# A change to a kernel

A Trainium2 kernel in raw Bass. Each change is traced through the code before it is run; then its result is given, and at the end why.

## The inputs

From the reference program:

~~~python
kernel_name = 'mk_decoder_postln_d1_seqx_r4_4ed880'
~~~

The reference program's inputs, by name, type and shape:

~~~text
x: float32 [4, 512, 512]
ctx_2048: float32 [4, 512, 512]
L0_attn_Wqkv: float32 [512, 1536]
L0_attn_bqkv: float32 [1536]
L0_attn_Wo: float32 [512, 512]
L0_attn_bo: float32 [512]
L0_xattn_w: float32 [512]
L0_xattn_u: float32 [512]
L0_ffn_gate_w: int32 [2048, 512]
L0_ffn_gate_scale: float32 [2048]
L0_ffn_up_w: int32 [2048, 512]
L0_ffn_up_scale: float32 [2048]
L0_ffn_down_w: int32 [512, 2048]
L0_ffn_down_scale: float32 [512]
~~~

## The kernel

This version passes the check below. Parts that the changes do not touch are left out, as marked.

~~~python
from contextlib import ExitStack
import concourse.bass as bass
from concourse import mybir
ALU = mybir.AluOpType
ACT = mybir.ActivationFunctionType
F32 = mybir.dt.float32
F16 = mybir.dt.float16
BF16 = mybir.dt.bfloat16
B, S, D, NH, HD, I = 4, 512, 512, 16, 32, 2048
P = 128
T = S // P
NG = B * T
NHG = 4 * NG
IT = I // P
WS = 64.0
SC = 1.0 / (float(HD) ** 0.5 * WS * WS)
EPS = 1e-5
EOFF = {0: 0, 1: 128, 2: 384, 3: 768}
TRI = ((2,), (1, 3), (0,))
TOFF = {0: 0, 1: 512, 3: 896, 2: 1024}
TBASE = {0: 1024, 1: 512, 2: 0}
CHUNKS = ((0, 128), (512, 640), (1024, 1536), (128, 512), (640, 1024))
SBANK, TBANK, GBANK = (0, 1, 2), (3, 4), (5, 6, 7)
CONSTS = ("ident", "mask", "cnt", "clip", "lt", "bv")
CONSTS2 = ("bo", "wc", "uc", "gs", "us")
X2IT, YTIT = (10, 11, 12, 13), (6, 7, 8, 9)
PVS, WKVS = 2, ((2, 6), (2, 15), (3, 4), (3, 10))
VCUT, WCUT, WCUT2 = 12, 3, 12
QOFF, V0, V1, U0, U1, U2, W0, W1, W2, W3 = 11, 2, 11, 3, 4, 13, 3, 12, 0, 6
EARLY, E0, YTS, ZPS, WOS, X2S = 4, 6, 2, 2, 4, 6
XLOAD, XSPLIT = (14, 15, 18, 19), (1, 2, 5, 6)
NSLOT, SP2, HOLD = (3, 1, 1, 1), 3, 11
class Timetable:
    def __init__(self):
        self.order, self.slot, self.held_back, self.place = [], 0, [], {}
        self.bank, self.before, self.unfinished = {}, {}, set()
        self.owner = {k: None for k in range(8)}
        self.turns = {k: 0 for k in range(8)}
        self.n_units = 0
    def add(self, *piece):
        self.place[piece] = len(self.order)
        self.order.append(piece)
    def late(self, slots, task):
        self.held_back.append((self.slot + slots, task))
        self.held_back.sort(key=lambda x: x[0])
    def tick(self):
        self.slot += 1
        while self.held_back and self.held_back[0][0] <= self.slot:
            self.held_back.pop(0)[1]()
    def flush(self, until=None):
        while self.held_back and until not in self.place:
            self.held_back.pop(0)[1]()
    def unit(self, *piece, pool=GBANK):
        def emptied(k):
            last = self.owner[k]
            never = (2 if last in self.unfinished else 1) << 30
            return (self.place.get(EMPTIED[last[0]](*last[1:]), never) if last else -1, self.turns[k])
        k = min(pool, key=emptied)
        if self.owner[k]:
            self.flush(EMPTIED[self.owner[k][0]](*self.owner[k][1:]))
        self.n_units += 1
        self.turns[k] = self.n_units
        self.bank[piece], self.before[piece], self.owner[k] = k, self.owner[k], piece
        return k
EMPTIED = {
    "qk": lambda n, kind: ("low", n, kind),
    "v": lambda b, t: ("vtake", b, t),
    "later": lambda b: ("suf", b),
    "pv": lambda n: ("t2", n),
    "sv": lambda n: ("t1", n),
    "spread": lambda n, which: ("t3", n) if which else ("eb", n),
    "wo": lambda b, t: ("r1", b, t),
    "x1t": lambda b, c: ("ek", b, c),
# ... lines 74 to 81 left out
def timetable():
    tt = Timetable()
    add, late, tick = tt.add, tt.late, tt.tick
    def qk_units(n):
        def part(kind, p):
            if p == 0:
                tt.unit("qk", n, kind)
                tt.unfinished.add(("qk", n, kind))
            add("qk", n, kind, p)
            if p == 2:
                tt.unfinished.discard(("qk", n, kind))
                late(1, lambda: add("high", n, kind))
                late(2, lambda: low(kind))
        def low(kind):
            add("low", n, kind)
            add("put", n, kind)
            if kind == "k":
                late(0, lambda: add("stack", n))
        return [lambda kind=kind, p=p: part(kind, p) for kind in "qk" for p in range(3)]
    def v_units(b):
        def part(t, p):
            if p == 0:
                tt.unit("v", b, t)
                tt.unfinished.add(("v", b, t))
            add("v", b, t, p)
            if p == 2:
                tt.unfinished.discard(("v", b, t))
                late(1, lambda: add("vtake", b, t))
                if t == T - 1:
                    late(4, later)
        def later():
            tt.unit("later", b)
            add("later", b)
            late(1, lambda: add("suf", b))
        return [lambda t=t, p=p: part(t, p) for t in range(T) for p in range(3)]
    def wo_units(b):
        def part(t, p):
            if p == 0:
                tt.flush(("ol", 4 * b + 3))
                tt.unit("wo", b, t)
                tt.unfinished.add(("wo", b, t))
            add("wo", b, t, p)
            if p == 2:
                tt.unfinished.discard(("wo", b, t))
                late(1, lambda: residual(t))
        def residual(t):
            add("r1", b, t)
            if t == T - 1:
                add("rstd", 0, b, 0, T)
                late(1, lambda: add("norm", 0, b, 0, T))
        return [lambda t=t, p=p: part(t, p) for t in range(T) for p in range(3)]
    n_score, n_turn = [0], [0]
    def score(H, i):
        tt.unit("score", H, i, pool=SBANK[n_score[0] % 3:][:1])
        n_score[0] += 1
        add("score", H, i)
    def weigh(H, i):
        add("weigh", H, i)
        late(2, lambda: add("exp", H, i))
    def turn(H, item):
        tt.unit("turn", H, item, pool=TBANK[n_turn[0] % 2:][:1])
        n_turn[0] += 1
        add("turn", H, item)
        late(0, lambda: add("et", H, item))
    def spread(n, which):
        tt.unit("spread", n, which)
        add("spread", n, which)
        if which == 0:
            late(1, lambda: add("eb", n))
    def normed(n, hold):
        def first():
            add("t1", n)
            add("t2", n)
        tt.unfinished.discard(("pv", n))
        late(2, first)
        return lambda: (late(1, lambda: add("t3", n)), late(1 + hold, lambda: add("oh", n)),
                        late(4 + hold, lambda: add("ol", n)))
    def wkv(b, c):
        def ek():
            if b or c:
                tt.flush(("divide", *divmod(T * b + c - 1, T), T - 1))
            add("ek", b, c)
        tt.flush(("norm", 0, b, 0, T))
        tt.unit("x1t", b, c)
        add("x1t", b, c)
        late(1, ek)
        late(2, lambda: add("scan_q", b, c))
        late(3, lambda: add("scan_p", b, c))
        for k in range(T):
            late(4 + k, lambda k=k: add("divide", b, c, k))
    def yt(b, t):
        def residual():
            add("r2", b, t)
            if t == T - 1:
                add("rstd", 1, b, 0, T)
                late(1, lambda: add("norm", 1, b, 0, T))
                if b + 1 < B:
                    add("load_ct", b + 1)
        tt.flush(("divide", b, T - 1, T - 1))
        tt.unit("yt", b, t)
        add("yt", b, t)
        late(3, residual)
    def x2t(b, c):
        tt.flush(("norm", 1, b, 0, T))
        tt.unit("x2t", b, c)
        add("x2t", b, c)
        add("x2h", b, c)
        add("x2l", b, c)
    def gu_parts(b, it, pools):
        def part(p):
            name = "gate" if p < 2 else "up"
            if p % 2 == 0:
                tt.unit(name, b, it, pool=pools[p // 2])
                tt.unfinished.add((name, b, it))
            add(name, b, it, p % 2)
            if p % 2:
                tt.unfinished.discard((name, b, it))
            if p == 1:
                add("th", b, it)
                add("aa", b, it)
# ... lines 202 to 206 left out
    def gu(b, it):
        for u in gu_parts(b, it, ((0, 2), (1, 3))):
            u()
    def y(b, t):
        tt.unit("y", b, t)
        add("y", b, t)
        add("yd", b, t)
        add("r3", b, t)
        add("rstd", 2, b, t, t + 1)
        late(1, lambda: last(b, t))
    def last(b, t):
        add("norm", 2, b, t, t + 1)
        add("out", b, t)
# ... lines 220 to 225 left out
    add("scale_bqk")
    add("split_w", 2)
    for u in qk_units(0):
        u()
    tick()
    tick()
    add("split_w", 3)
    add("split_w", 4)
    for u in v_units(0):
        u()
        tick()
    for i in (3, 2, 1, 0):
        score(0, i)
        weigh(0, i)
        tick()
    extra = {}
    def at(n, slot, *piece):
        extra.setdefault((n, slot), []).append(piece)
    at(1, 1, "load_second")
    at(1, 6, "small")
    at(2, WOS, "split_wo")
    at(3, 3, "load_f", "wu")
    for b in range(B):
        at(b + 1, 3, "load_rest", b)
        at(b + 3, 8, "add_bo", b)
    for k in range(T):
        at(7, 4 * k + ZPS, "zero", "wu", k)
    for b in range(B - 1):
        m = 4 * (b + 1)
        for c, (g, slot) in enumerate(WKVS):
            at(m + g, slot, "wkv", b, c)
        if b < B - 2:
            for t in range(T):
                at(m + 4, YTS + (14 - YTS) * t // 3, "yt", b, t)
        for k in range(T):
            at(4 * b + 1 + XLOAD[k] // 16, XLOAD[k] % 16, "load_x", b + 1, k)
            at(4 * b + 2, XSPLIT[k], "split_x", b + 1, k)
    at(NG - 2, 0, "load_f", "wg")
    for k in range(T):
        at(NG - 2, X2S + 3 * k, "x2t", 0, k)
        at(NG - 1, k, "zero", "wg", k)
    at(8, 0, "load_ds")
    calls = {"wkv": wkv, "yt": yt, "x2t": x2t}
    slot_turn = ((1, 2), None, (0, 0), (0, 1))
    rest = {}
    def finish(n, slot):
        g = (n + 1) % T
        s0 = NSLOT[g]
        if slot == s0:
            tt.unit("sv", n)
            add("sv", n)
            spread(n, 0)
            rest[n] = normed(n, HOLD if g == 1 and n >= T else 0)
        if slot == s0 + SP2:
            spread(n, 1)
            rest[n]()
    for n in range(NG):
        b, g = divmod(n, T)
        qs = qk_units(n + 2) if n + 2 < NG else []
        if n == 0:
            todo = [(qk_units(1), 0, 6), (qs, 9, 16)]
        elif g == T - 1:
            vs = v_units(b + 1) if b + 1 < B else []
            todo = [(vs[:VCUT], V0, V1), (qs, V1, 16)]
            if b == B - 1:
                todo = [([u for it in range(EARLY) for u in gu_parts(0, it, (GBANK, GBANK))], E0, 16)]
        elif g == 0:
            wos = wo_units(b - 1)
# ... lines 294 to 296 left out
        elif g == 2 and b:
            todo = [(wos[WCUT2:], W2, W3), (qs, QOFF, 16)]
        else:
            todo = [(qs, QOFF, 16)]
        per = [[] for _ in range(16)]
# ... lines 302 to 304 left out
        for slot in range(16):
            h, k = divmod(slot, 4)
            H = 4 * n + h
            tick()
            if H + 1 < NHG:
                score(H + 1, 3 - k)
            if n and slot == PVS:
                tt.unit("pv", n - 1)
                tt.unfinished.add(("pv", n - 1))
                add("pv", n - 1)
            if slot_turn[k] and H >= slot_turn[k][0]:
                turn(H - slot_turn[k][0], slot_turn[k][1])
            if H + 1 < NHG:
                weigh(H + 1, 3 - k)
            if n:
                finish(n - 1, slot)
            for u in per[slot]:
                u()
            for what, *a in extra.get((n, slot), ()):
                if what in calls:
                    calls[what](*a)
                else:
                    add(what, *a)
                    if what == "split_wo":
                        add("load_ct", 0)
        add("emx", n)
        late(1, lambda n=n: add("expand", n))
    add("load_f", "wd")
    turn(NHG - 1, 2)
    tt.unit("pv", NG - 1)
    add("pv", NG - 1)
    spread(NG - 1, 0)
    tt.unit("sv", NG - 1)
    add("sv", NG - 1)
    rest[NG - 1] = normed(NG - 1, 0)
    tick()
    spread(NG - 1, 1)
    rest[NG - 1]()
    tick()
    wo3 = wo_units(B - 1)
    wk3 = [lambda c=c: wkv(B - 1, c) for c in range(T)]
    for it in range(IT):
        if it >= EARLY:
            gu(0, it)
        tick()
        if it < 4:
            for u in wo3[3 * it:3 * it + 3]:
                u()
            tick()
# ... lines 354 to 356 left out
        if 4 <= it < 12:
            add("zero", "wd", 2 * it - 8)
            add("zero", "wd", 2 * it - 7)
        if it in X2IT:
            x2t(1, X2IT.index(it))
        tick()
    for b in range(B):
        if b:
            for it in range(IT):
# ... lines 366 to 370 left out
                if b == 1 and it in YTIT:
                    yt(B - 1, YTIT.index(it))
                if b + 1 < B and it in X2IT:
                    x2t(b + 1, X2IT.index(it))
        for t in range(T):
            y(b, t)
            tick()
            tick()
    tt.flush()
    return tt
class Waiting:
    def __init__(self, e):
        self.e, self.had = e, {}
    def wait_ge(self, sem, value):
        if self.had.get(id(sem), 0) < value:
            self.had[id(sem)] = value
            self.e.wait_ge(sem, value)
def decoder_layer(nc, xT, x, ctxT, wqkv, bqk, bv, wo, bo, wcol, ucol, gateT, gsc, upT, usc, downT, dsc,
                  cmask, ccnt, clt, out):
    with ExitStack() as ctx:
        build(nc, ctx, xT, x, ctxT, wqkv, bqk, bv, wo, bo, wcol, ucol, gateT, gsc, upT, usc, downT, dsc,
              cmask, ccnt, clt, out)
def build(nc, ctx, xT, x, ctxT, wqkv, bqk, bv, wo, bo, wcol, ucol, gateT, gsc, upT, usc, downT, dsc,
          cmask, ccnt, clt, out):
    def sb(stack, name, shape, dt):
        return stack.enter_context(nc.sbuf_tensor(name, shape, dt))
    wu = sb(ctx, "wu", [P, T, I], F16)
    woh, wol = sb(ctx, "woh", [P, T, D], F16), sb(ctx, "wol", [P, T, D], F16)
    X = [sb(ctx, f"x{b}", [P, T, D], F32) for b in range(B)]
    CT = sb(ctx, "ct", [P, T, S], F32)
    EK, EK2, EKV = (sb(ctx, n, [P, S], F32) for n in ("ek", "ek2", "ekv"))
    PS, QS_ = sb(ctx, "ps", [P, S + 1], F32), sb(ctx, "qs_", [P, S + 1], F32)
    MASK, IDENT = sb(ctx, "mask", [P, S], F32), sb(ctx, "ident", [P, P], F32)
    LT = sb(ctx, "lt", [P, P + 16], F32)
    SUF = sb(ctx, "suf", [P, B, 16], F32)
    CNT, CLIP = sb(ctx, "cnt", [P, 16], F32), sb(ctx, "clip", [P, T], F32)
    BO = sb(ctx, "bo", [P, D], F32)
    DS = BO
    BQK, BV = sb(ctx, "bqk", [P, 8], F32), sb(ctx, "bv", [P, T], F32)
    WC, UC = sb(ctx, "wc", [P, T], F32), sb(ctx, "uc", [P, T], F32)
    EW, NMU, MU2 = sb(ctx, "ew", [P, T], F32), sb(ctx, "nmu", [P, T], F32), sb(ctx, "mu2", [P, T], F32)
    GS, US, GT, CC = (sb(ctx, n, [P, IT], F32) for n in ("gs", "us", "gt", "cc"))
    NT, HALF = sb(ctx, "nt", [P, 1], F32), sb(ctx, "half", [P, T], F32)
    NM, DEN, EM, D2 = (sb(ctx, n, [P, 4, 16], F32) for n in ("nm", "den", "em", "d2"))
    ST, MV = sb(ctx, "st", [P, 12, T, 6], F32), sb(ctx, "mv", [P, 12, T, 2], F32)
    VE, RS = sb(ctx, "ve", [P, 12, T], F32), sb(ctx, "rs", [P, 12, T], F32)
    with ExitStack() as a:
        wqh, wql = sb(a, "wqh", [P, T, 3 * D], F16), sb(a, "wql", [P, T, 3 * D], F16)
        QS, KS = sb(a, "qs", [P, 2, 4, S], F16), sb(a, "ks", [P, 2, 4, S], F16)
        XT = sb(a, "xt", [P, 2, S], F32)
        xh, xl = sb(a, "xh", [P, T, S], F16), sb(a, "xl", [P, T, S], F16)
        HILO = {"q": sb(a, "qhl", [P, 2, S], F16), "k": sb(a, "khl", [P, 2, S], F16)}
        VV = sb(a, "v", [P, 2, T, D], F32)
        EE = sb(a, "ee", [P, 7 * 1280], F32)
        RX, EX, EB = (sb(a, n, [P, S], F32) for n in ("rx", "ex", "eb"))
        oh, ol = sb(a, "oh", [P, T, S], F16), sb(a, "ol", [P, T, S], F16)
    with ExitStack() as f:
        wg = sb(f, "wg", [P, T, I], F16)
        TH, HF = sb(f, "th", [P, 2, S], F32), sb(f, "hf", [P, 2, S], F32)
        wd = sb(f, "wd", [P, IT, D], F16)
        x2h, x2l = sb(f, "x2h", [P, 2, T, S], F16), sb(f, "x2l", [P, 2, T, S], F16)
        HS = [(sb(f, f"hh{it}", [P, S], BF16), sb(f, f"hl{it}", [P, S], F16)) for it in range(IT)]
        sb(f, "pad1", [P, 19 * 256], F32)
        YS = sb(f, "ys", [P, 2, D], F32)
    E = [EE[:, k * 1280:(k + 1) * 1280] for k in range(3)]
    ET = [EE[:, (k + 3) * 1280:(k + 4) * 1280] for k in range(4)]
    STG = EE[:, 0:T * 3 * D].rearrange("p (k n) -> p k n", k=T)
    PSB = ctx.enter_context(nc.psum_tensor("psb", [P, 8, 512], F32))
    SCR = nc.dram_tensor("parts", (NG, 2, 2, P, S), F16).ap()
    xTk = xT.rearrange("(k p) t -> k p t", p=P)
    wk = wqkv.rearrange("(k p) n -> p k n", p=P)
    outT = out.rearrange("(b t p) d -> b t p d", p=P, t=T)
    WF = {"wu": (wu, upT), "wg": (wg, gateT), "wd": (wd, downT)}
    const_of = {"ident": (IDENT[:], cmask[:, S:S + P]), "mask": (MASK[:], cmask[:, 0:S]), "cnt": (CNT[:], ccnt[:, 0:16]),
                "clip": (CLIP[:], ccnt[:, 16:20]), "lt": (LT[:], clt), "bv": (BV[:], bv), "bo": (BO[:], bo),
                "wc": (WC[:], wcol), "uc": (UC[:], ucol), "gs": (GS[:], gsc), "us": (US[:], usc)}
    tt = timetable()
    bank, before = tt.bank, tt.before
    sems = {}
    def sem(name):
        if name not in sems:
            sems[name] = ctx.enter_context(nc.semaphore("s_" + name))
        return sems[name]
    count, done = {}, {}
    for name, *a in tt.order:
        if name in ("qk", "v", "wo", "gate", "up") and a[-1] != (1 if name in ("gate", "up") else 2):
            continue
        key = (name, a[0]) if name in ("load_f", "zero") else (name, "qk".index(a[1])) if name == "put" else name
        count[key] = count.get(key, 0) + 1
        a = a[:-1] if name in ("qk", "v", "wo", "gate", "up") else a
        done[(name, *a)] = count[key]
    def by(name, *a):
        return sem(name), done[(name, *a)]
    def by_xt(b, k):
        return sem(f"xt{k}"), 16 * (b + 1)
    def by_split_w(c, k=T - 1):
        return sem("wl"), 4 * c + k + 1
    def by_split_x(b, k):
        return sem(f"xl{k % 2}"), 2 * b + k // 2 + 1
    def by_put(n, kind):
        return sem(f"put{kind}"), 16 * (n + 1)
    def by_stack(n, kind):
        return sem(f"stack{kind}{n % 2}"), 64 * (n // 2 + 1)
    def by_norm(kind, b, t):
        return sem(f"norm{kind}"), 4 * b + t + 1
    def by_zero(name, k):
        return sem("zero_" + name), k + 1
    def by_consts():
        return sem("consts"), 16 * len(CONSTS)
    def by_consts2():
        return sem("consts2"), 16 * len(CONSTS2)
    def by_emptied(unit):
        last = before[unit]
        return by(*EMPTIED[last[0]](*last[1:])) if last else None
    def parts_of(w):
        return [(c, a0, a1) for c, (a0, a1) in enumerate(CHUNKS) if a0 <= w < a1][0]
    def staged(b, k):
        return CT[:, k, :] if b == 0 and k >= 2 else XT[:, k % 2, :]
    block = ctx.enter_context(nc.Block())
    @block.tensor
    def _(e):
        pe = Waiting(e)
        def emptied(unit):
            if before[unit]:
                pe.wait_ge(*by_emptied(unit))
        def qk(n, kind, p):
            b, g = divmod(n, T)
            c0 = (0 if kind == "q" else D) + g * P
            bk = bank["qk", n, kind]
            if p == 0:
                emptied(("qk", n, kind))
                pe.wait_ge(*by_split_w(parts_of(c0)[0]))
                for k in range(T):
# ... lines 504 to 508 left out
            if p == 2:
                mm.then_inc(sem("qk"), 1)
        def v(b, t, p):
            bk = bank["v", b, t]
# ... lines 513 to 523 left out
        def later(b):
            bk = bank["later", b]
            emptied(("later", b))
            pe.wait_ge(*by("vtake", b, T - 1))
            pe.wait_ge(*by_consts())
            for g in range(T):
                for j in range(1, T):
                    mm = e.matmul(PSB[:, bk, 4 * g:4 * g + 4], VV[:, b % 2, j, g * P:(g + 1) * P],
                                  LT[:, P + 4 * j:P + 4 * j + 4], start=(j == 1), stop=(j == T - 1))
            mm.then_inc(sem("later"), 1)
        def score(H, i):
            n, h = divmod(H, 4)
            sl, w = n % 2, P * (i + 1)
            emptied(("score", H, i))
            pe.wait_ge(*by_stack(n, "q"))
            pe.wait_ge(*by_stack(n, "k"))
            e.matmul(PSB[:, bank["score", H, i], 0:w], QS[:, sl, h, i * P:(i + 1) * P], KS[:, sl, h, 0:w],
                     start=True, stop=True).then_inc(sem("score"), 1)
        def turn(H, item):
            bk, base = bank["turn", H, item], TBASE[item]
            blocks = [(j, i) for j in TRI[item] for i in range(j, T)]
            emptied(("turn", H, item))
            pe.wait_ge(*by("exp", H, min(i for _, i in blocks)))
            pe.wait_ge(*by_consts())
            for j, i in blocks:
                o = TOFF[j] - base + (i - j) * P
                mm = e.transpose(PSB[:, bk, o:o + P], E[H % 3][:, EOFF[i] + j * P:EOFF[i] + (j + 1) * P], IDENT[:])
            mm.then_inc(sem("turn"), 1)
        def pv(n):
            b, g = divmod(n, T)
            bk = bank["pv", n]
            emptied(("pv", n))
            pe.wait_ge(*by("et", 4 * n + 3, 2))
            pe.wait_ge(*by("vtake", b, T - 1))
            for j in range(T):
                for h in range(4):
                    mm = e.matmul(PSB[32 * h:32 * h + 32, bk, j * P:S],
                                  VV[:, b % 2, j, g * P + 32 * h:g * P + 32 * h + 32],
                                  ET[h][:, TOFF[j]:TOFF[j] + (T - j) * P], start=(j == 0), stop=(j == T - 1))
            mm.then_inc(sem("pv"), 1)
        def sv(n):
            b, g = divmod(n, T)
            emptied(("sv", n))
            pe.wait_ge(*by("vtake", b, T - 1))
            pe.wait_ge(*by_consts())
            for j in range(T):
                mm = e.matmul(PSB[:, bank["sv", n], j * P:(j + 1) * P], VV[:, b % 2, j, g * P:(g + 1) * P], LT[:, 0:P],
                              start=True, stop=True)
            mm.then_inc(sem("sv"), 1)
        def spread(n, which):
            emptied(("spread", n, which))
            pe.wait_ge(sem("rx" if which else "ex"), n + 1)
            src = RX if which else EX
            for i in range(T):
                mm = e.transpose(PSB[:, bank["spread", n, which], i * P:(i + 1) * P], src[:, i * P:(i + 1) * P], IDENT[:])
            mm.then_inc(sem(f"spread{which}"), 1)
        def wo_part(b, t, p):
# ... lines 581 to 590 left out
            if p == 2:
                mm.then_inc(sem("wo"), 1)
        def flip(name, b, k, src):
            for c in range(T):
                mm = e.transpose(PSB[:, bank[name, b, k], c * P:(c + 1) * P], src(c), IDENT[:])
            mm.then_inc(sem(name), 1)
        def gate_up(name, b, it, half):
            bk, wt, s = bank[name, b, it], wg if name == "gate" else wu, b % 2
            if half == 0:
                emptied((name, b, it))
                pe.wait_ge(*by("x2h", b, T - 1))
                pe.wait_ge(*by("x2l", b, T - 1))
                pe.wait_ge(*by_zero("wg", T - 1))
                pe.wait_ge(*by_zero("wu", T - 1))
            for k in (2 * half, 2 * half + 1):
                for xt in (x2h, x2l):
# ... lines 607 to 610 left out
        def y(b, t):
            bk = bank["y", b, t]
            emptied(("y", b, t))
            pe.wait_ge(*by_zero("wd", IT - 1))
            for it in range(IT):
                pe.wait_ge(*by("hh", b, it))
                e.matmul(PSB[:, bk, :], HS[it][0][:, t * P:(t + 1) * P], wd[:, it, :], start=(it == 0), stop=False)
                pe.wait_ge(*by("hl", b, it))
                mm = e.matmul(PSB[:, bk, :], HS[it][1][:, t * P:(t + 1) * P], wd[:, it, :], start=False,
                              stop=(it == IT - 1))
            mm.then_inc(sem("y"), 1)
        for name, *a in tt.order:
# ... lines 623 to 645 left out
            elif name == "yt":
                b, t = a
                emptied(("yt", b, t))
                pe.wait_ge(sem("y2"), 4 * b + 4)
                flip("yt", b, t, lambda c: CT[:, c, t * P:(t + 1) * P])
            elif name == "x2t":
# ... lines 652 to 660 left out
    def _(e):
        act = Waiting(e)
        def split_x(b, k):
            act.wait_ge(*by_xt(b, k))
            if b:
                act.wait_ge(*by("qk", 4 * b - 1, "k"))
                act.wait_ge(*by("v", b - 1, T - 1))
            e.activation(xh[:, k, :], staged(b, k), ACT.Copy).then_inc(sem("split_x"), 1)
        def split_w(c):
            a0, a1 = CHUNKS[c]
            act.wait_ge(sem(f"w{c}"), 16)
            e.activation(wqh[:, :, a0:a1], STG[:, :, a0:a1], ACT.Copy, scale=WS).then_inc(sem("wh"), 1)
        def high(n, kind):
            col = BQK[:, T * "qk".index(kind) + n % T:T * "qk".index(kind) + n % T + 1]
            act.wait_ge(*by("qk", n, kind))
            act.wait_ge(*by("scale_bqk"))
            if n:
                act.wait_ge(*by_put(n - 1, kind))
            e.activation(HILO[kind][:, 0, :], PSB[:, bank["qk", n, kind], :], ACT.Identity,
                         bias=col).then_inc(sem("high"), 1)
        def vtake(b, t):
            act.wait_ge(*by("v", b, t))
            if b >= 2:
                act.wait_ge(*by("pv", 4 * b - 5))
                act.wait_ge(*by("sv", 4 * b - 5))
            e.activation(VV[:, b % 2, t, :], PSB[:, bank["v", b, t], :], ACT.Copy,
                         scale=1.0 / WS).then_inc(sem("vtake"), 1)
        def exp(H, i):
            n, h = divmod(H, 4)
            col, dst = 4 * h + i, E[H % 3][:, EOFF[i]:EOFF[i] + P * (i + 1)]
            act.wait_ge(*by("weigh", H, i))
            e.activation(dst, dst, ACT.Exp, bias=NM[:, n % 4, col:col + 1], scale=-1.0,
                         accum_out=DEN[:, n % 4, col:col + 1]).then_inc(sem("exp"), 1)
        def et(H, item):
            n, h = divmod(H, 4)
            base, width = TBASE[item], P * sum(T - j for j in TRI[item])
            act.wait_ge(*by("turn", H, item))
            if n:
                act.wait_ge(*by("pv", n - 1))
            else:
                act.wait_ge(*by_split_w(len(CHUNKS) - 1))
            e.activation(ET[h][:, base:base + width], PSB[:, bank["turn", H, item], 0:width],
                         ACT.Copy).then_inc(sem("et"), 1)
        def emx(n):
            act.wait_ge(*by("weigh", 4 * n + 3, 0))
            act.wait_ge(sem("nt"), 1)
            e.activation(EM[:, n % 4, :], NM[:, n % 4, :], ACT.Exp, bias=NT[:, 0:1]).then_inc(sem("emx"), 1)
        def eb(n):
            act.wait_ge(sem("spread0"), n + 1)
            if n:
                act.wait_ge(*by("ol", n - 1))
            e.activation(EB[:], PSB[:, bank["spread", n, 0], :], ACT.Copy).then_inc(sem("eb"), 1)
        def o_high(n):
            b, g = divmod(n, T)
            act.wait_ge(*by("t3", n))
            if b:
                act.wait_ge(*by("wo", b - 1, T - 1))
            e.activation(oh[:, g, :], EB[:], ACT.Identity, bias=BV[:, g:g + 1]).then_inc(sem("oh"), 1)
        def ek(b, c):
            z = T * b + c
            act.wait_ge(*by("x1t", b, c))
            act.wait_ge(sem("small"), 4)
            if z:
                act.wait_ge(sem("scan_q"), z)
                act.wait_ge(sem("ekv"), z)
            src = PSB[:, bank["x1t", b, c], :]
            e.activation(EK[:], src, ACT.Exp, bias=NMU[:, c:c + 1]).then_inc(sem("ek1"), 1)
            if z:
                act.wait_ge(sem("y2"), z)
            e.activation(EK2[:], src, ACT.Exp, bias=MU2[:, c:c + 1]).then_inc(sem("ek"), 1)
        def x2_high(b, c):
            act.wait_ge(*by("x2t", b, c))
            if b >= 2:
                act.wait_ge(*by("up", b - 2, IT - 1))
            if b == 0:
                act.wait_ge(*by("qk", NG - 1, "k"))
                act.wait_ge(*by_stack(NG - 1, "q"))
                act.wait_ge(*by_stack(NG - 1, "k"))
                act.wait_ge(*by("v", B - 1, T - 1))
            e.activation(x2h[:, b % 2, c, :], PSB[:, bank["x2t", b, c], :], ACT.Copy, scale=WS).then_inc(sem("x2h"), 1)
        def th(b, it):
            z = b * IT + it
            act.wait_ge(*by("gate", b, it))
            act.wait_ge(sem("small"), 4)
            if z >= 2:
                act.wait_ge(sem("hf"), z - 1)
            e.activation(TH[:, it % 2, :], PSB[:, bank["gate", b, it], :], ACT.Tanh,
                         scale=GT[:, it:it + 1]).then_inc(sem("th"), 1)
        def hh(b, it):
            act.wait_ge(*by("hf", b, it))
            if b:
                act.wait_ge(*by("y", b - 1, T - 1))
            elif it >= 4:
                act.wait_ge(*by("pv", NG - 1))
                act.wait_ge(*by("sv", NG - 1))
                act.wait_ge(*by("et", NHG - 1, 2))
            e.activation(HS[it][0][:], HF[:, it % 2, :], ACT.Copy).then_inc(sem("hh"), 1)
        for name, *a in tt.order:
            if name == "split_x":
                split_x(*a)
            elif name == "split_w":
# ... lines 762 to 776 left out
            elif name == "split_wo":
                act.wait_ge(sem("wo_in"), 16)
                e.activation(woh[:], CT[:], ACT.Copy, scale=WS).then_inc(sem("woh"), 1)
            elif name == "small":
                act.wait_ge(*by_consts2())
# ... lines 782 to 791 left out
    def _(e):
        dve = Waiting(e)
        def split_w(c):
            a0, a1 = CHUNKS[c]
            dve.wait_ge(sem("wh"), c + 1)
            for k in range(T):
                e.scalar_tensor_tensor(out=wql[:, k, a0:a1], in0=STG[:, k, a0:a1], scalar=WS, in1=wqh[:, k, a0:a1],
                                       op0=ALU.mult, op1=ALU.subtract).then_inc(sem("wl"), 1)
        def low(n, kind):
            col = BQK[:, T * "qk".index(kind) + n % T:T * "qk".index(kind) + n % T + 1]
            dve.wait_ge(*by("high", n, kind))
            e.scalar_tensor_tensor(out=HILO[kind][:, 1, :], in0=PSB[:, bank["qk", n, kind], :], scalar=col,
                                   in1=HILO[kind][:, 0, :], op0=ALU.add, op1=ALU.subtract).then_inc(sem("low"), 1)
        def weigh(H, i):
            n, h = divmod(H, 4)
            w, col = P * (i + 1), 4 * h + i
            dve.wait_ge(*by("score", H, i))
            dve.wait_ge(*by_consts())
            if H >= 3:
                dve.wait_ge(*by("turn", H - 3, 2))
            else:
                dve.wait_ge(*by_split_w(len(CHUNKS) - 1))
            e.tensor_tensor_reduce(E[H % 3][:, EOFF[i]:EOFF[i] + w], PSB[:, bank["score", H, i], 0:w],
                                   MASK[:, S - w:S], -SC, CLIP[:, i:i + 1], ALU.add, ALU.min,
                                   NM[:, n % 4, col:col + 1]).then_inc(sem("weigh"), 1)
        def expand(n):
            dve.wait_ge(sem("d2"), n + 1)
            e.reciprocal(D2[:, n % 4, :], D2[:, n % 4, :]).then_inc(sem("rec"), 1)
        def t1_t2(n):
            b, g = divmod(n, T)
# ... lines 822 to 824 left out
            for i in range(T):
                cut = slice(i * P, (i + 1) * P)
                op = e.scalar_tensor_tensor(out=EB[:, cut], in0=PSB[:, bank["sv", n], cut],
                                            scalar=SUF[:, b, 4 * g + i:4 * g + i + 1], in1=EB[:, cut], op0=ALU.add,
                                            op1=ALU.mult)
            op.then_inc(sem("t1"), 1)
            dve.wait_ge(*by("t1", n))
            dve.wait_ge(*by("pv", n))
            e.tensor_tensor(EB[:], PSB[:, bank["pv", n], :], EB[:], ALU.add).then_inc(sem("t2"), 1)
        def t3(n):
            dve.wait_ge(*by("t2", n))
            dve.wait_ge(sem("spread1"), n + 1)
            e.tensor_tensor(EB[:], EB[:], PSB[:, bank["spread", n, 1], :], ALU.mult).then_inc(sem("t3"), 1)
        def o_low(n):
            g = n % T
            dve.wait_ge(*by("oh", n))
            e.scalar_tensor_tensor(out=ol[:, g, :], in0=EB[:], scalar=BV[:, g:g + 1], in1=oh[:, g, :], op0=ALU.add,
                                   op1=ALU.subtract).then_inc(sem("ol"), 1)
        def stats(kind, b, t, name):
            z = 4 * kind + b
            dve.wait_ge(*by(name, b, t))
            e.bn_stats(ST[:, z, t, :], X[b][:, t, :]).then_inc(sem(f"bs{kind}"), 1)
            dve.wait_ge(sem(f"bs{kind}"), 4 * b + t + 1)
            e.bn_aggr(MV[:, z, t, :], ST[:, z, t, :]).then_inc(sem(f"ba{kind}"), 1)
        def r1(b, t):
            dve.wait_ge(*by("wo", b, t))
            dve.wait_ge(sem("xb"), 4 * b + t + 1)
            e.scalar_tensor_tensor(out=X[b][:, t, :], in0=PSB[:, bank["wo", b, t], :], scalar=1.0 / WS,
                                   in1=X[b][:, t, :], op0=ALU.mult, op1=ALU.add).then_inc(sem("r1"), 1)
            stats(0, b, t, "r1")
        def r2(b, t):
            dve.wait_ge(*by("yt", b, t))
            dve.wait_ge(*by_norm(0, b, t))
            e.tensor_tensor(X[b][:, t, :], PSB[:, bank["yt", b, t], :], X[b][:, t, :], ALU.add).then_inc(sem("r2"), 1)
            stats(1, b, t, "r2")
        def rstd(kind, b, t0, t1):
            z = 4 * kind + b
            dve.wait_ge(sem(f"ba{kind}"), 4 * b + t1)
            e.tensor_scalar(VE[:, z, t0:t1], MV[:, z, t0:t1, 1], EPS, None, ALU.add).then_inc(sem("ve"), 1)
        def norm(kind, b, t0, t1):
            z = 4 * kind + b
            dve.wait_ge(*by("rstd", kind, b, t0, t1))
            for t in range(t0, t1):
                e.tensor_scalar(X[b][:, t, :], X[b][:, t, :], MV[:, z, t, 0:1], RS[:, z, t:t + 1], ALU.subtract,
                                ALU.mult).then_inc(sem(f"norm{kind}"), 1)
        def scan_q(b, c):
            z = T * b + c
            dve.wait_ge(sem("ek1"), z + 1)
            dve.wait_ge(sem("ct"), 16 * (b + 1))
            e.tensor_tensor(EKV[:], EK[:], CT[:, c, :], ALU.mult).then_inc(sem("ekv"), 1)
            dve.wait_ge(sem("ew"), 1)
            if z:
                dve.wait_ge(sem("den"), z)
            e.tensor_tensor_scan(QS_[:, 1:S + 1], EW[:, c:c + 1].broadcast_to([P, S]), EK[:], 0.0, ALU.mult,
                                 ALU.add).then_inc(sem("scan_q"), 1)
        def scan_p(b, c):
            z = T * b + c
            dve.wait_ge(sem("ekv"), z + 1)
            if z:
                dve.wait_ge(sem("num"), z)
            e.tensor_tensor_scan(PS[:, 1:S + 1], EW[:, c:c + 1].broadcast_to([P, S]), EKV[:], 0.0, ALU.mult,
                                 ALU.add).then_inc(sem("scan_p"), 1)
        def divide(b, c, k):
            cut = slice(k * P, (k + 1) * P)
            dve.wait_ge(sem("den"), T * b + c + 1)
            e.reciprocal(EK2[:, cut], EK2[:, cut]).then_inc(sem("rcp"), 1)
        def zero(name, k):
            dst = WF[name][0]
            dve.wait_ge(sem(name + "_in"), 16)
            e.tensor_scalar(dst[:, k, :], dst[:, k, :], -128.0, None, ALU.add).then_inc(sem("zero_" + name), 1)
        def x2_low(b, c):
            s = b % 2
            dve.wait_ge(*by("x2h", b, c))
            e.scalar_tensor_tensor(out=x2l[:, s, c, :], in0=PSB[:, bank["x2t", b, c], :], scalar=WS, in1=x2h[:, s, c, :],
                                   op0=ALU.mult, op1=ALU.subtract).then_inc(sem("x2l"), 1)
        def aa(b, it):
            dve.wait_ge(*by("th", b, it))
            e.scalar_tensor_tensor(out=TH[:, it % 2, :], in0=TH[:, it % 2, :], scalar=1.0,
                                   in1=PSB[:, bank["gate", b, it], :], op0=ALU.add,
                                   op1=ALU.mult).then_inc(sem("aa"), 1)
        def hf(b, it):
            z = b * IT + it
            dve.wait_ge(*by("aa", b, it))
            dve.wait_ge(*by("up", b, it))
            if z >= 2:
                dve.wait_ge(sem("hl"), z - 1)
            e.scalar_tensor_tensor(out=HF[:, it % 2, :], in0=TH[:, it % 2, :], scalar=CC[:, it:it + 1],
                                   in1=PSB[:, bank["up", b, it], :], op0=ALU.mult, op1=ALU.mult).then_inc(sem("hf"), 1)
        def yd(b, t):
            j = b * T + t
            dve.wait_ge(*by("y", b, t))
            dve.wait_ge(*by("ol", NG - 1))
            dve.wait_ge(sem("ds"), 16)
            if j >= 2:
                dve.wait_ge(sem("r3"), j - 1)
            e.tensor_tensor(YS[:, j % 2, :], PSB[:, bank["y", b, t], :], DS[:], ALU.mult).then_inc(sem("yd"), 1)
        def r3(b, t):
            j = b * T + t
            dve.wait_ge(*by("yd", b, t))
            dve.wait_ge(*by("x2t", b, T - 1))
            e.tensor_tensor(X[b][:, t, :], YS[:, j % 2, :], X[b][:, t, :], ALU.add).then_inc(sem("r3"), 1)
            stats(2, b, t, "r3")
        for name, *a in tt.order:
            if name == "split_w":
                split_w(*a)
            elif name == "scale_bqk":
                dve.wait_ge(sem("bqk"), 16)
                e.tensor_scalar(BQK[:], BQK[:], WS, None, ALU.mult).then_inc(sem("scale_bqk"), 1)
            elif name == "low":
                low(*a)
# ... lines 935 to 947 left out
            elif name == "split_wo":
                dve.wait_ge(sem("woh"), 1)
                for k in range(T):
                    e.scalar_tensor_tensor(out=wol[:, k, :], in0=CT[:, k, :], scalar=WS, in1=woh[:, k, :], op0=ALU.mult,
                                           op1=ALU.subtract).then_inc(sem("wol"), 1)
            elif name == "small":
                dve.wait_ge(*by_consts2())
                e.tensor_scalar(NMU[:], UC[:], 0.0, -1.0, ALU.max, ALU.mult).then_inc(sem("small"), 1)
                e.tensor_scalar(MU2[:], UC[:], 0.0, None, ALU.min).then_inc(sem("small"), 1)
                e.tensor_scalar(GT[:], GS[:], 0.5 / WS, None, ALU.mult).then_inc(sem("small"), 1)
                e.scalar_tensor_tensor(out=CC[:], in0=GS[:], scalar=0.5 / (WS * WS), in1=US[:], op0=ALU.mult,
                                       op1=ALU.mult).then_inc(sem("small"), 1)
            elif name == "r1":
                r1(*a)
            elif name == "r2":
                r2(*a)
            elif name == "rstd":
                rstd(*a)
            elif name == "norm":
                norm(*a)
            elif name == "scan_q":
                scan_q(*a)
            elif name == "scan_p":
                scan_p(*a)
            elif name == "divide":
                divide(*a)
            elif name == "zero":
                zero(*a)
            elif name == "x2l":
                x2_low(*a)
            elif name == "aa":
                aa(*a)
            elif name == "hf":
                hf(*a)
            elif name == "yd":
                yd(*a)
            elif name == "r3":
                r3(*a)
    @block.gpsimd
    def _(e):
        pool = Waiting(e)
        def split_x(b, k):
            pool.wait_ge(*by("split_x", b, k))
            e.tensor_tensor(xl[:, k, :], staged(b, k), xh[:, k, :], ALU.subtract).then_inc(sem(f"xl{k % 2}"), 1)
        def emx(n):
            r = n % 4
            pool.wait_ge(*by("emx", n))
            pool.wait_ge(*by_consts())
            e.tensor_tensor(D2[:, r, :], EM[:, r, :], CNT[:], ALU.mult).then_inc(sem("d2a"), 1)
            pool.wait_ge(sem("d2a"), n + 1)
            pool.wait_ge(*by("exp", 4 * n + 3, 0))
            e.tensor_tensor(D2[:, r, :], D2[:, r, :], DEN[:, r, :], ALU.add).then_inc(sem("d2"), 1)
        def widened(src, n):
            v = src[:, n % 4, :].rearrange("p (h i) -> p i h", h=4)
            return v.unsqueeze(3).broadcast_to([P, T, 4, 32])
        def expand(n):
            pool.wait_ge(*by("emx", n))
            if n:
                pool.wait_ge(sem("spread0"), n)
            e.tensor_scalar(EX[:].rearrange("p (i h r) -> p i h r", i=T, h=4), widened(EM, n), 1.0, 0.0, ALU.mult,
                            ALU.add).then_inc(sem("ex"), 1)
            pool.wait_ge(sem("rec"), n + 1)
            if n:
                pool.wait_ge(sem("spread1"), n)
            e.tensor_scalar(RX[:].rearrange("p (i h r) -> p i h r", i=T, h=4), widened(D2, n), 1.0, 0.0, ALU.mult,
                            ALU.add).then_inc(sem("rx"), 1)
        def rstd(kind, b, t0, t1):
            z = 4 * kind + b
            pool.wait_ge(sem("ve"), done["rstd", kind, b, t0, t1])
            pool.wait_ge(sem("half"), 1)
            e.tensor_tensor(RS[:, z, t0:t1], VE[:, z, t0:t1], HALF[:, t0:t1], ALU.pow).then_inc(sem("rstd"), 1)
        def scan_q(b, c):
            z = T * b + c
            pool.wait_ge(sem("one"), z + 1)
            pool.wait_ge(sem("ekv"), z + 1)
            e.tensor_tensor(CT[:, c, :], EK2[:], CT[:, c, :], ALU.mult).then_inc(sem("c2"), 1)
            pool.wait_ge(sem("c2"), z + 1)
            pool.wait_ge(sem("scan_q"), z + 1)
            pool.wait_ge(sem("edge"), 2)
            e.tensor_tensor(EK2[:], EK2[:], QS_[:, 0:S], ALU.add).then_inc(sem("den"), 1)
        def scan_p(b, c):
            z = T * b + c
            pool.wait_ge(sem("scan_p"), z + 1)
            e.tensor_tensor(CT[:, c, :], CT[:, c, :], PS[:, 0:S], ALU.add).then_inc(sem("num"), 1)
        def divide(b, c, k):
            z = T * b + c
            if k == T - 1:
                pool.wait_ge(sem("num"), z + 1)
                pool.wait_ge(sem("rcp"), 4 * z + 4)
                e.tensor_tensor(CT[:, c, :], CT[:, c, :], EK2[:], ALU.mult).then_inc(sem("y2"), 1)
        def load_f(name):
            dst, src = WF[name]
            if name == "wg":
                pool.wait_ge(*by("qk", NG - 1, "k"))
                pool.wait_ge(*by("v", B - 1, T - 1))
            elif name == "wd":
                pool.wait_ge(*by("score", NHG - 1, 0))
            e.dma_start(dst[:], src.rearrange("(k p) n -> p k n", p=P)).then_inc(sem(name + "_in"), 16)
        def hl(b, it):
            pool.wait_ge(*by("hh", b, it))
            e.tensor_tensor(HS[it][1][:], HF[:, it % 2, :], HS[it][0][:], ALU.subtract).then_inc(sem("hl"), 1)
        e.memset(NT[:], -10000.0).then_inc(sem("nt"), 1)
        for name, *a in tt.order:
            if name == "split_x":
                split_x(*a)
            elif name == "emx":
                emx(*a)
            elif name == "expand":
                expand(*a)
            elif name == "add_bo":
                b = a[0]
                pool.wait_ge(sem(f"x{b}"), 16)
                pool.wait_ge(*by_consts2())
                for t in range(T):
                    e.tensor_tensor(X[b][:, t, :], X[b][:, t, :], BO[:], ALU.add).then_inc(sem("xb"), 1)
            elif name == "small":
                e.memset(HALF[:], -0.5).then_inc(sem("half"), 1)
                e.memset(PS[:, 0:1], 0.0).then_inc(sem("edge"), 1)
                e.memset(QS_[:, 0:1], 0.0).then_inc(sem("edge"), 1)
            elif name == "rstd":
                rstd(*a)
            elif name == "ek":
                pool.wait_ge(*by("ek", *a))
                e.memset(EK2[:, 0:1], 1.0).then_inc(sem("one"), 1)
            elif name == "scan_q":
                scan_q(*a)
            elif name == "scan_p":
                scan_p(*a)
            elif name == "divide":
                divide(*a)
            elif name == "load_f":
                load_f(*a)
            elif name == "hl":
                hl(*a)
    @block.sync
    def _(e):
        sp = Waiting(e)
        def load_x(b, k):
            if b and k >= 2:
                sp.wait_ge(*by_split_x(b, k - 2))
            elif b:
                sp.wait_ge(*by_split_x(b - 1, k if b == 1 else k + 2))
            e.dma_start(staged(b, k), xTk[k, :, b * S:(b + 1) * S]).then_inc(sem(f"xt{k}"), 16)
        def load_w(c):
            a0, a1 = CHUNKS[c]
            e.dma_start(STG[:, :, a0:a1], wk[:, :, a0:a1]).then_inc(sem(f"w{c}"), 16)
        def stack(n):
            if n >= 2:
                sp.wait_ge(*by("score", 4 * (n - 2) + 3, 0))
            for kind, dst in (("q", QS), ("k", KS)):
                sp.wait_ge(*by_put(n, kind))
                for r in range(4):
                    part = (r // 2) if kind == "q" else (r % 2)
                    e.dma_start(dst[32 * r:32 * r + 32, n % 2, :, :],
                                SCR[n, "qk".index(kind)][part].rearrange("(h p) t -> p h t",
                                                                         p=32)).then_inc(sem(f"stack{kind}{n % 2}"), 16)
        for name, *a in tt.order:
# ... lines 1105 to 1117 left out
            elif name == "put":
                n, kind = a
                sp.wait_ge(*by("low", n, kind))
                e.dma_start(SCR[n, "qk".index(kind)].rearrange("l f t -> f l t"),
                            HILO[kind][:]).then_inc(sem(f"put{kind}"), 16)
            elif name == "stack":
                stack(*a)
# ... lines 1125 to 1127 left out
            elif name == "load_second":
# ... lines 1129 to 1131 left out
                sp.wait_ge(*by_split_x(0, 3))
                e.dma_start(CT[:], wo.rearrange("(k p) n -> p k n", p=P)).then_inc(sem("wo_in"), 16)
            elif name == "load_ct":
                b = a[0]
                if b:
                    sp.wait_ge(*by("yt", b - 1, T - 1))
                else:
                    sp.wait_ge(sem("wol"), T)
                e.dma_start(CT[:], ctxT.rearrange("(c p) t -> p c t", p=P)[:, :, b * S:(b + 1) * S]).then_inc(sem("ct"), 16)
            elif name == "load_ds":
                sp.wait_ge(sem("xb"), 4 * B)
# ... lines 1143 to 1165 left out
def kernel(x, ctx_2048, L0_attn_Wqkv, L0_attn_bqkv, L0_attn_Wo, L0_attn_bo, L0_xattn_w, L0_xattn_u,
# ... lines 1167 to 1170 left out
    def c(a):
        return np.ascontiguousarray(a)
    def cols(a, k):
        return c(np.asarray(a).reshape(k, P).T)
# ... lines 1175 to 1190 left out
    for name, a in ins.items():
        arrays[f"in_{name}"] = a
        args.append(nc.dram_tensor(f"in_{name}", a.shape, mybir.dt.from_np(a.dtype), kind="ExternalInput").ap())
    args.append(nc.dram_tensor("out_0", (B * S, D), F32, kind="ExternalOutput").ap())
# ... lines 1195 to 1198 left out
~~~

## The check

Each version is built for the chip and then run in the instruction-level simulator with its race detector on. The run must end, and the outputs must be finite and agree with the reference within bounds. A version can fail by a data race, a semaphore race, a deadlock, NaN or inf, wrong values, a read of memory that it has not written, or a refusal by the build. The simulator fills memory that was never written with NaN and refuses most reads of bytes that still belong to an earlier tile. The race detector takes semaphore waits and drains, with what follows from them, as order. Queue order serves between TensorE's matmuls and transposes, except in the row-tile case below; on another engine it does not order a compute instruction's write after an earlier compute instruction's read, whatever the distance. It also counts as data races, when nothing orders them, two engines on one PSUM bank and 32-partition quadrant, reads included; two matmuls from different row tiles of one tiling mode into one bank and quadrant; and two Pool instructions in which different Q7 cores both read or both write the same 16 partitions, the cores being counted from each operand's start partition. A wait on an engine's compute instruction covers its earlier compute instructions. Most reads of SBUF or PSUM bytes last written under another tensor's name are refused, padding included.

## Change 1, to the kernel above

~~~diff
--- before.py
+++ after.py
@@ -159,7 +159,7 @@
     def wkv(b, c):
         def ek():
             if b or c:
-                tt.flush(("divide", *divmod(T * b + c - 1, T), T - 1))
+                tt.flush(("divide", *divmod(T * b + c - 1, T)))
             add("ek", b, c)
         tt.flush(("norm", 0, b, 0, T))
         tt.unit("x1t", b, c)
@@ -167,8 +167,7 @@
         late(1, ek)
         late(2, lambda: add("scan_q", b, c))
         late(3, lambda: add("scan_p", b, c))
-        for k in range(T):
-            late(4 + k, lambda k=k: add("divide", b, c, k))
+        late(5, lambda: add("divide", b, c))
     def yt(b, t):
         def residual():
             add("r2", b, t)
@@ -177,7 +176,7 @@
                 late(1, lambda: add("norm", 1, b, 0, T))
                 if b + 1 < B:
                     add("load_ct", b + 1)
-        tt.flush(("divide", b, T - 1, T - 1))
+        tt.flush(("divide", b, T - 1))
         tt.unit("yt", b, t)
         add("yt", b, t)
         late(3, residual)
@@ -884,10 +883,6 @@
                 dve.wait_ge(sem("num"), z)
             e.tensor_tensor_scan(PS[:, 1:S + 1], EW[:, c:c + 1].broadcast_to([P, S]), EKV[:], 0.0, ALU.mult,
                                  ALU.add).then_inc(sem("scan_p"), 1)
-        def divide(b, c, k):
-            cut = slice(k * P, (k + 1) * P)
-            dve.wait_ge(sem("den"), T * b + c + 1)
-            e.reciprocal(EK2[:, cut], EK2[:, cut]).then_inc(sem("rcp"), 1)
         def zero(name, k):
             dst = WF[name][0]
             dve.wait_ge(sem(name + "_in"), 16)
@@ -969,8 +964,6 @@
                 scan_q(*a)
             elif name == "scan_p":
                 scan_p(*a)
-            elif name == "divide":
-                divide(*a)
             elif name == "zero":
                 zero(*a)
             elif name == "x2l":
@@ -1029,12 +1022,11 @@
             z = T * b + c
             pool.wait_ge(sem("scan_p"), z + 1)
             e.tensor_tensor(CT[:, c, :], CT[:, c, :], PS[:, 0:S], ALU.add).then_inc(sem("num"), 1)
-        def divide(b, c, k):
+        def divide(b, c):
             z = T * b + c
-            if k == T - 1:
-                pool.wait_ge(sem("num"), z + 1)
-                pool.wait_ge(sem("rcp"), 4 * z + 4)
-                e.tensor_tensor(CT[:, c, :], CT[:, c, :], EK2[:], ALU.mult).then_inc(sem("y2"), 1)
+            pool.wait_ge(sem("num"), z + 1)
+            pool.wait_ge(sem("den"), z + 1)
+            e.tensor_tensor(CT[:, c, :], CT[:, c, :], EK2[:], ALU.divide).then_inc(sem("y2"), 1)
         def load_f(name):
             dst, src = WF[name]
             if name == "wg":
~~~

### Trace

1. Hunks in order.
- `ek()` now flushes for `("divide", b, c)` with two indices instead of three.
- `wkv` adds one "divide" piece at offset 5 instead of four at offsets 4 to 7.
- `yt` flushes for `("divide", b, T - 1)`.
- The Vector `divide` (reciprocal of EK2, sem `rcp`) goes.
- The Vector dispatch of "divide" goes.
- The Pool `divide` drops `k`, waits on `num` and `den`, and runs `ALU.divide` on CT[:, c, :] and EK2, incrementing `y2`.

2. Piece names. `divmod(T * b + c - 1, T)` for b=0,c=1 gives (0,0), for b=1,c=0 gives (0,3), and for b=3,c=3 gives (3,2). Each matches `add("divide", b, c)`. The `yt` flush names (b,3), which is added too. In `done`, "divide" is counted by name only, and no printed line calls `by("divide", ...)`. The Pool dispatch `divide(*a)` gives two values to two parameters. The names agree.

3. Does anything still wait on `rcp`? Its only printed wait was `pool.wait_ge(sem("rcp"), 4 * z + 4)`, and that line is removed with the increment. The semaphore is never created now. No deadlock comes from it.

4. New Pool instruction, z=0. `den` reaches 1 from `EK2 = EK2 + QS_[:, 0:S]`, and `num` reaches 1 from `CT = CT + PS`. Both are Pool instructions, with scan_q at offset 2 and scan_p at offset 3, ahead of divide at offset 5. The waits `num >= 1` and `den >= 1` cover the two inputs. For z=7 they are 8 and 8, and for z=15 they are 16 and 16. `num` and `den` each have one increment per z, all on Pool, so no other increment can meet them. The in-place output CT starts at partition 0, as do both inputs, so each Q7 core keeps its own 16 partitions.

5. Operand legality. CT and EK2 are F32 [128,512] in SBUF, with no PSUM operand. Is divide an ALU operation that Pool takes? The Trainium skill does not say. The kernel's Pool `rstd` runs `ALU.pow` through the same call, which shows a non-trivial float op there but does not prove divide. This remains a small risk of refusal.

6. EK2 overwrite. ACT writes EK2 for z after `act.wait_ge(sem("y2"), z)`. For z=1 that is y2 >= 1, the completion of the divide that read EK2 for z=0. The earlier Pool reads and writes (c2, den) come before that divide, the latter by its own wait. The memset of EK2[:, 0:1] waits for `by("ek", *a)`, and `one` gates c2. EK2 has no Vector access left, so the removed ordering is not needed for it.

7. The removed Vector wait `den >= z+1` also told the Vector engine about Pool. Which Vector write leaned on it?
- QS_: `scan_q` has its own `dve.wait_ge(sem("den"), z)` before writing QS_. `Waiting` used to suppress it, because `had` was already z from divide; it is now emitted. For z=1 the value is 1, from den of z=0, whose piece comes earlier.
- PS: `scan_p` waits `num >= z`.
- CT: the Vector engine only reads it, and Pool's c2 waits `ekv >= z+1`.

8. EKV is the subtle one. `scan_q` for z writes EKV before its den wait, while scan_p for z-1 on the same engine read EKV, and queue order does not cover a write after a read. Did the den wait cover it? No: den of z-1 needs `scan_q >= z` and precedes `num`, so it never proved scan_p complete. The cover can come through `ek1 >= z+1`. The ACT ek waits scan_q and ekv at z, which are both older than scan_p z-1, so in that case it must come from other ACT waits.

9. Trace the tightest printed spacing, (2,15) to (3,4), which is 5 slots. With the first at S, scan_p is added at tick S+3. The weigh of slot S+3 follows it on Vector, and its exp is due S+5. The next ek is due S+6. The exp waits `by("weigh", H, i)`, and a wait on an instruction covers earlier ones, scan_p included. EK's ek1 comes later on ACT, so the EKV write is ordered. The 9-slot and 6-slot gaps have more such exps. Across batches the gap is longer still.

10. Did the old forced flush matter here? Before, at S+6 the last divide was due S+7, so the flush pulled it and everything due before it ahead of ek. Now divide is placed at S+5 and the flush is empty. The next scan_q at S+7 and scan_p at S+8 follow divide, so no piece order inverts.

11. Tail for b=3: the calls of `wk3` are in left-out lines, so exact ticks cannot be formed. The old code had divides up to offset 7, with the next scan_q two ticks after its wkv. A flush that had to keep scan_q behind them implies about 5 ticks of spacing, during which Vector runs gate/up work (aa, hf) and ACT runs hh, which waits `by("hf", b, it)`. That is the same kind of cover for EKV. The placement of hh is left out, so the tail stays slightly open.

12. CT and `yt`. PE waits `y2 >= 4b+4`, and y2 still increments once per z: 4 for b=0, 16 for b=3. The flush puts divide (b,3) before yt. `load_ct` waits on `yt`, which follows all four y2. For b=0 and 1, the last wkv is at (3,10), its divide lands at slot 15, and yt starts at slot 2 of the next group. Nothing inverts.

13. Did another engine use the rcp chain through y2 to learn about Vector? y2 still implies num, then scan_p, and through den also scan_q and ekv. Later Vector work was known only up to the reciprocals. Pool's other writes have their own waits: `rec` and `spread1` before RX, `spread0` before EX, `hh` before hl. ACT's TH write waits `hf`. No printed line needs the reciprocals.

14. PSUM banks. `unit` picks by `place` of emptying pieces, so a changed order may shift choices. Each choice still writes `before`, and `emptied` waits on it. "x1t" is emptied by "ek", whose semaphore counts the second activation, after both reads.

15. Values. CT·(1/EK2) becomes CT/EK2 over the same positive denominator, exponentials plus a scan of exponentials. Differences are rounding only, and no new zero appears. Element 0 is 1.0 + QS_[:,0], which is 1.

16. Weighing. Semaphores, names and buffers close. The riskiest new access is Pool's divide reading EK2 and CT in place, closed by the `den` and `num` waits at z+1 and, for reuse, by ACT's `y2 >= z`. Residual risks are builder acceptance of divide on Pool and the EKV reuse in the unseen tail schedule. The forecast is a pass.

Verdict before the run: it passes the check (chance of passing: 77 in 100).

### Result

The version was refused by the build.

~~~text
AssertionError: tensor_tensor on nc.gpsimd: divide with in0 dt.float32, in1 dt.float32 and out dt.float32 has no Pool-engine datapath: with a floating-point out the Pool engine runs only pow, or add, subtract and mult on floating-point inputs (neuron-cc: NCC_IBIR766 "the Pool engine only supports pow/add/subtract/mult for float TensorTensor", or NCC_IXCG966 / NCC_IXCG083 when in0 is a 32- or 64-bit integer); use nc.vector.tensor_tensor
  line 390, in decoder_layer: build(nc, ctx, xT, x, ctxT, wqkv, bqk, bv, wo, bo, wcol, ucol, gateT, gsc, upT, usc, downT, dsc,
  line 979, in build: @block.gpsimd
  line 1069, in _: divide(*a)
  line 1029, in divide: e.tensor_tensor(CT[:, c, :], CT[:, c, :], EK2[:], ALU.divide).then_inc(sem("y2"), 1)
~~~

## Why change 1 failed

Another version passed the same check. Against the failing version (the hunks that bear on the fault; 6 others are left out):

~~~diff
--- before.py
+++ after.py
@@ -159,7 +159,7 @@
     def wkv(b, c):
         def ek():
             if b or c:
-                tt.flush(("divide", *divmod(T * b + c - 1, T)))
+                tt.flush(("divide", *divmod(T * b + c - 1, T), T - 1))
             add("ek", b, c)
         tt.flush(("norm", 0, b, 0, T))
         tt.unit("x1t", b, c)
@@ -167,7 +167,8 @@
         late(1, ek)
         late(2, lambda: add("scan_q", b, c))
         late(3, lambda: add("scan_p", b, c))
-        late(5, lambda: add("divide", b, c))
+        for k in range(T):
+            late(4 + k, lambda k=k: add("divide", b, c, k))
     def yt(b, t):
         def residual():
             add("r2", b, t)
@@ -176,7 +177,7 @@
                 late(1, lambda: add("norm", 1, b, 0, T))
                 if b + 1 < B:
                     add("load_ct", b + 1)
-        tt.flush(("divide", b, T - 1))
+        tt.flush(("divide", b, T - 1, T - 1))
         tt.unit("yt", b, t)
         add("yt", b, t)
         late(3, residual)
@@ -883,9 +887,13 @@
                 dve.wait_ge(sem("num"), z)
             e.tensor_tensor_scan(PS[:, 1:S + 1], EW[:, c:c + 1].broadcast_to([P, S]), EKV[:], 0.0, ALU.mult,
                                  ALU.add).then_inc(sem("scan_p"), 1)
+        def divide(b, c, k):
+            cut = slice(k * P, (k + 1) * P)
+            dve.wait_ge(sem("den"), T * b + c + 1)
+            e.reciprocal(EK2[:, cut], EK2[:, cut]).then_inc(sem("rcp"), 1)
         def zero(name, k):
             dst = WF[name][0]
-            dve.wait_ge(sem(name + "_in"), 16)
+            dve.wait_ge(sem(f"{name}_in{k * T // dst.shape[1]}"), 16)
             e.tensor_scalar(dst[:, k, :], dst[:, k, :], -128.0, None, ALU.add).then_inc(sem("zero_" + name), 1)
         def x2_low(b, c):
             s = b % 2
@@ -964,6 +972,8 @@
                 scan_q(*a)
             elif name == "scan_p":
                 scan_p(*a)
+            elif name == "divide":
+                divide(*a)
             elif name == "zero":
                 zero(*a)
             elif name == "x2l":
@@ -1022,19 +1032,22 @@
             z = T * b + c
             pool.wait_ge(sem("scan_p"), z + 1)
             e.tensor_tensor(CT[:, c, :], CT[:, c, :], PS[:, 0:S], ALU.add).then_inc(sem("num"), 1)
-        def divide(b, c):
+        def divide(b, c, k):
             z = T * b + c
-            pool.wait_ge(sem("num"), z + 1)
-            pool.wait_ge(sem("den"), z + 1)
-            e.tensor_tensor(CT[:, c, :], CT[:, c, :], EK2[:], ALU.divide).then_inc(sem("y2"), 1)
-        def load_f(name):
+            if k == T - 1:
+                pool.wait_ge(sem("num"), z + 1)
+                pool.wait_ge(sem("rcp"), 4 * z + 4)
+                e.tensor_tensor(CT[:, c, :], CT[:, c, :], EK2[:], ALU.mult).then_inc(sem("y2"), 1)
+        def load_f(name, k):
             dst, src = WF[name]
+            m = dst.shape[1] // T
             if name == "wg":
                 pool.wait_ge(*by("qk", NG - 1, "k"))
                 pool.wait_ge(*by("v", B - 1, T - 1))
             elif name == "wd":
                 pool.wait_ge(*by("score", NHG - 1, 0))
-            e.dma_start(dst[:], src.rearrange("(k p) n -> p k n", p=P)).then_inc(sem(name + "_in"), 16)
+            e.dma_start(dst[:, m * k:m * k + m, :],
+                        src.rearrange("(k p) n -> p k n", p=P)[:, m * k:m * k + m, :]).then_inc(sem(f"{name}_in{k}"), 16)
         def hl(b, it):
             pool.wait_ge(*by("hh", b, it))
             e.tensor_tensor(HS[it][1][:], HF[:, it % 2, :], HS[it][0][:], ALU.subtract).then_inc(sem("hl"), 1)
~~~

The cause is one line in the Pool `divide`: `e.tensor_tensor(CT[:, c, :], CT[:, c, :], EK2[:], ALU.divide)`. `CT` and `EK2` are both allocated as F32, so in0, in1 and out are all float32. The message states the rule that decides the case: with a floating-point output, the Pool engine runs only pow, or add, subtract and mult on floating-point inputs. The builder asserts while the `@block.gpsimd` body is being traced, when `divide(*a)` is first dispatched. No semaphore, schedule or value plays a part: `timetable()` has already returned by then, and the program it orders is never run.

The rule comes from the message. The code agrees with it: in the passing kernel the printed Pool `tensor_tensor` calls use only subtract, mult, add and pow.

The repair restores the Vector `e.reciprocal(EK2[:, cut], EK2[:, cut])` in four cuts with its dispatch, and the Pool product `ALU.mult` behind `rcp >= 4 * z + 4`. The three timetable hunks bring back the four divide pieces and the flush names that go with them. This cures the fault, since division is carried out by a reciprocal on the Vector engine and a legal multiply on Pool.

On a chip. The build refuses this version, so no program exists and nothing reaches a chip.

The trace in hindsight. Step 5 went wrong. It reached the deciding question, whether Pool takes `ALU.divide`, and left it as "a small risk of refusal". It leaned on `ALU.pow` in the Pool `rstd` as a sign that non-trivial float operations work. The message shows that pow is one named exception, not a sample of a wider set. The printed code gave a hint: the passing kernel took reciprocals of `EK2` on the Vector engine in four cuts, with semaphore `rcp`, only to multiply on Pool. One Pool divide would have been far simpler if it were legal. That is a hint and not proof. Step 16 then ranked the Pool access as closed by its waits, which say nothing about legality.

Step 11 also inferred "about 5 ticks of spacing" from the flush. The flush runs inside `ek`, before the next `scan_q` is due, and the calls of `wk3` are in left-out lines, so the spacing stayed an inference. The data orders argued in the other steps were not run.

To carry over. When a change moves an elementwise operation to the Pool engine, check the exact ALU operation with its dtypes against what that engine runs before tracing any semaphore. For a float32 `tensor_tensor` output the message allows only pow, add, subtract and mult.
